# Cross-attention with routed LoRA and nearest-neighbour graph mixing

A Trainium2 kernel in raw Bass, and a series of changes to it. Each change is traced through the code, then its result is given.

The kernel runs four batches through routed LoRA, cross-attention and layer norm, then eight rounds of mixing points over a nearest-neighbour graph. `tile_order` lists the PSUM tiles of the batches and of the first round, once each, and Tensor, Act, Pool and Vector each walk that list and do their own share of a tile. Tile number n, counted from 0, lives in slot n % 4 of four 1024-column PSUM slots; `slot_full` says that Tensor has filled it, and the `read_by` table says which count marks it as read. Named semaphores order everything else: the high and low halves of each split operand, the DMA transfers, and the double-buffered `p_full` of the mixing rounds.

## The inputs

The reference program's inputs, by name, type and shape:

~~~text
x: float32 [4, 256, 512]
ctx_4096: float32 [4, 64, 512]
fside_BxSxS_0: float32 [4, 256, 256]
mask_BxS2_ik0: int32 [4, 64]
L0_xattn_lora_B: float32 [8, 512, 64]
L0_xattn_router_W: float32 [8, 512]
L0_xattn_router_b: float32 [8]
L1_xattn_Wq: float32 [512, 512]
L1_xattn_bq: float32 [512]
L1_xattn_Wk: float32 [512, 512]
L1_xattn_bk: float32 [512]
L1_xattn_Wv: float32 [512, 512]
L1_xattn_bv: float32 [512]
L1_xattn_Wo: float32 [512, 512]
L1_xattn_bo: float32 [512]
L1_xattn_ln_g: float32 [512]
L1_xattn_ln_b: float32 [512]
~~~

## The kernel

This version passes the check below. Parts that the changes do not touch are left out, as marked.

~~~python
from contextlib import ExitStack
import concourse.bass as bass
from concourse import mybir
ALU = mybir.AluOpType
ACT = mybir.ActivationFunctionType
F32 = mybir.dt.float32
F32R = mybir.dt.float32r
BF16 = mybir.dt.bfloat16
I32 = mybir.dt.int32
U32 = mybir.dt.uint32
AX_X = mybir.AxisListType.X
P = 128
B, S, H = 4, 256, 512
V = 64
NH, HD = 32, 16
NE, R = 8, 64
KC = H // P
ST = S // P
HC = P // HD
NBLK, LAYERS = 4, 2
TOPK = 8
SLOPE = 0.01
LORA_SCALE = 32.0 / R
QK_SCALE = HD ** -0.5
MASKED = -1e30
TAKEN = -2.0 ** 127
NAN_LIMIT = 1e4
LN_EPS = 1e-5
PART = 2 * HD
STACKED = 3 * PART + 4
SLOTS = 4
SLOT = 1024
def tile_order():
    order = [("square", 0, 0), ("distance", 0, 0), ("distance", 0, 1), ("lora_a", 0, 0), ("router", 0, 0),
             ("keys", 0, 0), ("mixed", 0, 0), ("update", 0, 0), ("values", 0, 0), ("query", 0, 0),
             ("rows", 0, 0), ("adjacency", 0, 0)]
    for b in range(B - 1):
        n = b + 1
        order += [("lora_a", n, 0), ("scores", b, 0), ("scores", b, 1), ("square", n, 0), ("router", n, 0),
                  ("scores", b, 2), ("scores", b, 3), ("mixed", n, 0), ("distance", n, 0), ("shift", b, 0),
                  ("update", n, 0), ("weights", b, 0), ("weights", b, 1)]
        order += [("output", b - 1, 0)] * (b > 0)
        order += [("weights", b, 2), ("distance", n, 1), ("attend", b, 0), ("weights", b, 3), ("query", n, 0),
                  ("attend", b, 1), ("rows", n, 0), ("adjacency", n, 0)]
    b = B - 1
    order += [("scores", b, i) for i in range(4)]
    order += [("wp", 0, 0), ("shift", b, 0), ("wp", 1, 0), ("spread", 0, 0), ("output", b - 1, 0),
              ("weights", b, 0), ("weights", b, 1), ("weights", b, 2), ("attend", b, 0), ("weights", b, 3),
              ("attend", b, 1), ("wp", 2, 0), ("spread", 1, 0), ("output", b, 0), ("spread", 2, 0),
              ("wp", 3, 0), ("spread", 3, 0)]
    return order
def xattn_graph_kernel(nc, xT, ctx, ctxT, mask, maskT, fsideT, lora_BT, router_WT, router_b,
                       WqT, bq_cols, WkT, bk_cols, WvT, bv, WoT, bo, ln_g, ln_b, out):
    order = tile_order()
    use_of = {key: n for n, key in enumerate(order)}
    stack = ExitStack()
    with stack:
        front = ExitStack()
        def sb(name, shape, dt=F32, where=stack):
            return where.enter_context(nc.sbuf_tensor(name, shape, dt))
        def sem(name):
            return stack.enter_context(nc.semaphore(name))
# ... lines 63 to 67 left out
        def fb(name, shape, dt=F32):
            return sb(name, shape, dt, front)
        def under(*tensors):
            with ExitStack() as early:
                return [sb(name, shape, dt, early) for name, shape, dt in tensors]
# ... lines 73 to 131 left out
        per_count = fb("per_count", [P, B])
        stats = fb("stats", [P, ST, 6])
        mean_var = fb("mean_var", [P, ST, 2])
        dev = fb("dev", [P, ST])
        rstd = fb("rstd", [P, ST])
        eps = fb("eps", [P, 1])
        top8 = fb("top8", [P, 2, TOPK])
        bq_col = fb("bq_col", [P, KC])
        bk_col = fb("bk_col", [P, KC])
        mask_col_i = fb("mask_col_i", [P, B], I32)
        mask_col = fb("mask_col", [P, B])
        front.close()
        with ExitStack() as early:
# ... lines 145 to 152 left out
        psum = [stack.enter_context(nc.psum_tensor(f"slot{k}", [P, SLOT], F32)) for k in range(SLOTS)]
        loads = {}
        def load_sem(name):
            loads[name] = sem(f"load_{name}")
            return loads[name]
# ... lines 158 to 203 left out
        inv_loaded = sem("inv_loaded")
        last_inv = sem("last_inv")
        att_ready = sem("att_ready")
        sq_ready = sem("sq_ready")
        raw_ready = sem("raw_ready")
        sum_ready = sem("sum_ready")
        mask_ready = sem("mask_ready")
        k_stored = sem("k_stored")
        k_stack_zero = sem("k_stack_zero")
        k_stack_ones = sem("k_stack_ones")
        k_stacked = sem("k_stacked")
        next_k_stacked = sem("next_k_stacked")
        q_stacked = sem("q_stacked")
        shift_stacked = sem("shift_stacked")
        vblk_consts = sem("vblk_consts")
        norm_ready = sem("norm_ready")
        near_ready = sem("near_ready")
        adj_ready = sem("adj_ready")
        var_ready = sem("var_ready")
        dev_ready = sem("dev_ready")
# ... lines 224 to 236 left out
        def slot(key):
            return psum[use_of[key] % SLOTS]
        u_slot = [psum[(len(order) + k) % SLOTS] for k in (0, 1)]
        y_slot = [psum[(len(order) + k) % SLOTS] for k in (2, 3)]
        def wait_full(eng, *key):
            n = use_of[key]
            eng.wait_ge(slot_full[n % SLOTS], n // SLOTS + 1)
        read_by = {
            "lora_a": (low_ready, lambda b, i: b + 1), "keys": (k_ready, lambda b, i: KC),
            "values": (v_ready, lambda b, i: 1), "square": (norm_ready, lambda b, i: b + 1),
            "router": (mix_ready, lambda b, i: ST * (b + 1)), "distance": (near_ready, lambda b, i: KC * b + 2 * i + 2),
            "mixed": (mixT_lo_ready, lambda b, i: b + 1), "update": (raw_ready, lambda b, i: b + 1),
            "query": (q_ready, lambda b, i: KC * (b + 1)), "rows": (row_ready, lambda b, i: b + 1),
            "scores": (shift_ready, lambda b, i: 4 * b + i + 1), "shift": (shift_lo, lambda b, i: b + 1),
            "weights": (prob_ready, lambda b, i: KC * b + i + 1), "attend": (att_read, lambda b, i: 3 * (2 * b + i + 1)),
            "adjacency": (adj_ready, lambda b, i: b + 1), "output": (sum_ready, lambda b, i: b + 1),
            "wp": (u_lo_ready, lambda b, i: b + 1), "spread": (points_ready, lambda b, i: b + 1),
        }
        def wait_read(eng, n):
            kind, b, i = order[n]
            done, count = read_by[kind]
            eng.wait_ge(done, count(b, i))
        def full(ins, *key):
            ins.then_inc(slot_full[use_of[key] % SLOTS], 1)
        def loaded(eng, name, count=1):
            eng.wait_ge(loads[name], 16 * count)
        def chain(eng, step):
            count = [0]
            def link(ins):
                count[0] += 1
                ins.then_inc(step, 1)
                eng.wait_ge(step, count[0])
            return link
        bounce = [nc.dram_tensor(f"{name}_bounce", (2 * B, 2, 4, 2 * S), F32, kind="Internal").ap()
                  for name in ("sums", "inv")]
        k_bounce = [nc.dram_tensor(f"k_{part}_bounce", (KC, P, B, V), F32, kind="Internal").ap()
                    for part in ("hi", "lo")]
        def stack_keys(eng, b):
            for part, which in enumerate((0, 1, 0)):
                for a in range(2):
                    row = PART * part + HD * a
                    src = k_bounce[which].rearrange("c (j a d) b v -> b a d (c j) v", a=2, d=HD)[b, a]
                    eng.dma_start(k_stack[row:row + HD, :, a, :].bitcast(F32), src)\
                       .then_inc(next_k_stacked if b else k_stacked, 16)
        def stack_queries(eng, part, q):
            for j in range(HC // 2):
                eng.dma_start(q_stack[PART * part:PART * (part + 1), j::HC // 2, :].bitcast(F32),
                              q[PART * j:PART * (j + 1)].bitcast(F32))\
                   .then_inc(q_stacked, 16)
        block = stack.enter_context(nc.Block())
        @block.sync
        def _(sp):
            def load(dst, src, name):
                sp.dma_start(dst, src).then_inc(loads[name], 16)
            def chunks(w):
                return w.rearrange("(c p) n -> p c n", p=P)
            def load_x(b):
                load(x_in[:], xT.rearrange("(c p) (b s) -> b p c s", p=P, b=B)[b], f"x{b}")
            def load_xyz(b):
                load(xyz[0:V, :], ctx[b], f"xyz{b}")
                load(xyz_n[0:V, :], ctx[b], f"xyz{b}")
# ... lines 298 to 330 left out
            def stack_all_queries(b):
                if b >= 1:
                    wait_full(sp, "weights", b - 1, KC - 1)
                sp.wait_ge(q_hi_ready, b + 1)
                stack_queries(sp, 0, q_hi)
                stack_queries(sp, 1, q_hi)
                sp.wait_ge(q_lo_ready, b + 1)
                stack_queries(sp, 2, q_lo)
# ... lines 339 to 370 left out
            for b in range(B):
                sp.wait_ge(points_ready, B * (NBLK * LAYERS - 1) + b + 1)
                sp.dma_start(out[b].rearrange("(c p) n -> p c n", p=P), points[:, b]).then_inc(stored, 16)
            sp.wait_ge(stored, 16 * B)
        @block.tensor
        def _(pe):
            def mm(dst, lhsT, rhs, start, stop):
                return pe.matmul(dst, lhsT, rhs, start=start, stop=stop, skip_group_check=True)
            pe.wait_ge(consts, 2)
            def split_product(ps, w_hi, w_lo, y_hi, y_lo):
                for c in range(KC):
                    for step, (w, y) in enumerate(((w_hi, y_hi), (w_lo, y_hi), (w_hi, y_lo))):
                        for k in range(KC):
                            last = mm(ps[:, c * S:(c + 1) * S], w[:, k, c * P:(c + 1) * P], y[:, k, :],
                                      step == 0 and k == 0, step == 2 and k == KC - 1)
                return last
            def output(b, ps):
                pe.wait_ge(att_ready, b + 1)
                loaded(pe, "wo")
                for t in range(ST):
                    for k in range(KC):
                        last = mm(ps[:, t * H:(t + 1) * H], attT[:, k, t * P:(t + 1) * P], wo[:, k, :],
                                  k == 0, k == KC - 1)
                return last
            def wp(ps, n, b, blk):
                pe.wait_ge(p_hi_ready, n + 1)
                pe.wait_ge(p_lo_ready, n + 1)
                for m in range(KC):
                    dst = ps[:, m * S:(m + 1) * S]
                    for step, (pp, ww) in enumerate(((p_hi, fs_hi), (p_lo, fs_hi), (p_hi, fs_lo))):
                        for k in range(ST):
                            last = mm(dst, pp[:, b, k * H + m * P:k * H + (m + 1) * P], ww[:, blk, k, :],
                                      step == 0 and k == 0, step == 2 and k == ST - 1)
                return last
            def spread(ps, n, b):
                for uu, ready in ((u_hi, u_hi_ready), (u_lo, u_lo_ready)):
                    pe.wait_ge(ready, n + 1)
                    for o in range(ST):
                        for m in range(KC):
                            last = mm(ps[:, o * H:(o + 1) * H], uu[:, b % 2, m, o * P:(o + 1) * P],
                                      adj[:, b, m, :], uu is u_hi and m == 0, uu is u_lo and m == KC - 1)
                return last
            for key in order:
# ... lines 414 to 462 left out
                elif kind == "query":
                    pe.wait_ge(x1_lo_ready, b + 1)
                    pe.wait_ge(wq_lo_ready, 1)
                    last = split_product(ps, wq_hi, wq_lo, x1_hi, x1_lo)
# ... lines 467 to 484 left out
                elif kind == "weights":
                    pe.wait_ge(k_stack_ones, 1)
                    pe.wait_ge(k_stacked, 6 * 16)
                    if b >= 1:
                        pe.wait_ge(next_k_stacked, 6 * 16 * b)
                    pe.wait_ge(q_stacked, 3 * (HC // 2) * 16 * (b + 1))
                    pe.wait_ge(shift_stacked, 16 * (b + 1))
                    for j in range(4):
# ... lines 493 to 519 left out
                elif kind == "spread":
                    pe.wait_ge(adj_ready, b + 1)
                    last = spread(ps, b, b)
                full(last, *key)
            def all_batches(n, blk):
                def free_y(n):
                    pe.wait_ge(points_ready, n - 1)
                def wp_batch(b):
                    wp(u_slot[b % 2], n + b, b, blk).then_inc(wp_done, 1)
                def spread_batch(b):
                    free_y(n + b)
                    spread(y_slot[b % 2], n + b, b).then_inc(mix_done, 1)
                wp_batch(0)
                wp_batch(1)
# ... lines 534 to 546 left out
        def _(act):
# ... lines 548 to 553 left out
            def flat(x, pattern="p c n -> p (c n)"):
                return x[:].rearrange(pattern)
            def split_p(n, b):
                act.activation(p_hi[:, b, :], p_full[:, b % 2, :], ACT.Copy).then_inc(p_hi_ready, 1)
            def value_blocks(b):
# ... lines 559 to 561 left out
                else:
                    wait_full(act, "attend", b - 1, 1)
                lo = (b % 2) * V
                src = v_rows[lo:lo + V, b // 2].rearrange("p (j a i d) -> p j a i d", a=2, i=2, d=HD)
                dst = v_blk[:].rearrange("p (j a) n -> p j a n", a=2)
                for a in range(2):
                    for half in range(2):
                        col = 32 * a + HD * half
                        act.activation(dst[half * V:(half + 1) * V, :, a, col:col + HD], src[:, :, a, half],
                                       ACT.Copy)\
                           .then_inc(vblk_ready, 1)
            def split_x1(b):
                if b >= 1:
                    wait_full(act, "query", b - 1, 0)
                act.wait_ge(x1_ready, b + 1)
                act.activation(flat(x1_hi), flat(x1), ACT.Copy).then_inc(x1_hi_ready, 1)
            def deviation(b):
                if b == 0:
                    act.wait_ge(dve_consts, 4)
                act.wait_ge(var_ready, b + 1)
                act.activation(dev[:], mean_var[:, :, 1], ACT.Sqrt, bias=eps[:]).then_inc(dev_ready, 1)
            def keep_u(ps, b):
                act.activation(u_hi[:, b % 2].rearrange("p m o -> p (m o)"), ps[:], ACT.Copy)\
                   .then_inc(u_hi_ready, 1)
            def next_p(n, b):
                act.wait_ge(p_full_ready, n + B + b + 1)
                split_p(n, b)
            def split_first_p(b):
                act.wait_ge(p_full_ready, b + 1)
                split_p(b, b)
            for key in order:
                kind, b, i = key
                ps = slot(key)
                if kind == "lora_a":
                    if b >= 1:
                        wait_full(act, "router", b - 1, 0)
                    wait_full(act, *key)
                    act.activation(low[:], ps[0:R + NE, 0:S], ACT.Copy).then_inc(low_ready, 1)
# ... lines 600 to 605 left out
                elif kind == "square":
                    loaded(act, f"xyz{b}", 2)
                    if b >= 1:
                        wait_full(act, "square", b - 1, 0)
                    act.activation(xyz_sq[:], xyz[0:V, :], ACT.Square).then_inc(sq_ready, 1)
                    wait_full(act, *key)
# ... lines 612 to 618 left out
                elif kind == "mixed":
                    if b >= 1:
                        wait_full(act, "update", b - 1, 0)
                    wait_full(act, *key)
                    act.activation(flat(mixT_hi), ps[:], ACT.Copy).then_inc(mixT_ready, 1)
# ... lines 624 to 629 left out
                elif kind == "query":
                    if b >= 1:
                        wait_full(act, "weights", b - 1, KC - 1)
                    else:
                        loaded(act, "bq")
# ... lines 635 to 639 left out
                    act.activation(flat(q_hi), flat(q_full), ACT.Copy).then_inc(q_hi_ready, 1)
                elif kind == "shift":
                    if b >= 1:
                        wait_full(act, "weights", b - 1, KC - 1)
                    wait_full(act, *key)
                    act.activation(shiftT[0:NH, :], ps[0:NH, 0:S], ACT.Copy).then_inc(shift_hi, 1)
                    value_blocks(b)
                elif kind == "weights":
                    if i == 2:
                        if b + 1 < B:
                            split_x1(b + 1)
                        if b >= 1:
                            deviation(b - 1)
                    if b == 0 and i == 0:
                        act.wait_ge(mask_ready, 1)
                    if 4 * b + i >= 2:
                        bb, ii = divmod(4 * b + i - 2, 4)
                        wait_full(act, "attend", bb, ii // 2)
                    wait_full(act, *key)
                    act.activation(probT[:, i % 2, :], ps[:], ACT.Exp, bias=mask_col[:, b:b + 1],
                                   scale=QK_SCALE).then_inc(prob_ready, 1)
                    if key == ("weights", B - 2, KC - 1):
                        loaded(act, "fs")
                        act.activation(flat(fs_hi, "p k c o -> p (k c o)"), flat(fs_raw, "p k c o -> p (k c o)"),
                                       ACT.Copy).then_inc(fs_hi_ready, 1)
                    if key == ("weights", B - 1, KC - 1):
                        split_first_p(2)
                elif key == ("scores", B - 1, 0):
                    split_first_p(0)
                    split_first_p(1)
                elif kind == "wp":
                    wait_full(act, *key)
                    keep_u(ps, b)
                elif kind == "output" and b == B - 1:
                    deviation(B - 1)
                    split_first_p(B - 1)
                    next_p(0, 0)
                    next_p(0, 1)
                elif kind == "spread" and b >= 2:
                    next_p(0, b)
                elif kind == "attend":
                    if 2 * b + i >= 1:
                        act.wait_ge(sums_stored, 16 * (2 * b + i))
                    if i == 0:
                        wait_full(act, "update", min(b + 1, B - 1), 0)
                        if b >= 1:
                            wait_full(act, "output", b - 1, 0)
                    wait_full(act, *key)
                    act.activation(sums[V:2 * V, :], ps[V:2 * V, :], ACT.Copy).then_inc(att_read, 1)
# ... lines 689 to 692 left out
                elif kind == "adjacency":
                    wait_full(act, *key)
                    act.activation(adj[:, b].rearrange("p m n -> p (m n)"), ps[:].bitcast(BF16), ACT.Copy)\
                       .then_inc(adj_ready, 1)
            def blocks(n, last=False):
                def keep_next_u(b):
                    act.wait_ge(wp_done, n + b + 1 - B)
                    keep_u(u_slot[b % 2], b)
                keep_next_u(0)
                keep_next_u(1)
                for b in range(B):
                    if not last:
                        next_p(n, b)
                    if b + 2 < B:
                        keep_next_u(b + 2)
# ... lines 708 to 711 left out
        def _(pool):
# ... lines 713 to 725 left out
            for first in (3 * PART, 3 * PART + 2):
                link(pool.affine_select(out=parity[:], in_=parity[:], compare_op=ALU.not_equal, fill=1.0, base=-first,
                                        pattern=[[-1, 2]], channel_multiplier=1))
            def key_blocks(b):
                if b >= 1:
                    wait_full(pool, "scores", b - 1, 3)
                for c in range(KC):
                    pool.tensor_tensor(k_blk_hi[:, c],
                                       kT_hi[:, c, b * V:(b + 1) * V].bitcast(F32).unsqueeze(1)
                                       .broadcast_to([P, HC, V]),
                                       diag[:].unsqueeze(2).broadcast_to([P, HC, V]), ALU.mult)\
                        .then_inc(kblk_ready, 1)
            def low_part(lo, full, hi, ready):
                pool.tensor_tensor(lo, full, hi.bitcast(F32), ALU.subtract).then_inc(ready, 1)
            def split_p(b):
                low_part(p_lo[:, b, :], p_full[:, b % 2, :], p_hi[:, b, :], p_lo_ready)
            def split_x1(b):
                wait_full(pool, "query", b - 1, 0)
                pool.wait_ge(q_stacked, 3 * (HC // 2) * 16 * b)
                pool.wait_ge(x1_hi_ready, b + 1)
                low_part(x1_lo[:], x1[:], x1_hi[:], x1_lo_ready)
            def gain_and_offset(b):
                loaded(pool, "ln", 2)
                pool.wait_ge(normed, ST * (b + 1))
                pts = points[:, b]
                link(pool.tensor_tensor(pts, pts, g_all[:].unsqueeze(1).broadcast_to([P, ST, H]), ALU.mult))
                pool.tensor_tensor(pts, pts, b_all[:].unsqueeze(1).broadcast_to([P, ST, H]), ALU.add)\
                    .then_inc(ln_ready, 1)
            for key in order:
                kind, b, i = key
                if kind == "keys":
                    pool.wait_ge(loraB_hi_ready, 1)
                    low_part(loraB_lo[:], loraB_raw[:], loraB_hi[:], loraB_lo_ready)
# ... lines 759 to 768 left out
                elif kind == "values":
                    pool.wait_ge(wq_hi_ready, 1)
                    low_part(wq_lo[:], wq_raw[:], wq_hi[:], wq_lo_ready)
                    pool.wait_ge(k_hi_ready, 1)
                    low_part(kT_lo[:], k_full[:], kT_hi[:], k_lo_ready)
                    wait_full(pool, *key)
                    pool.memset(k_stack[:].bitcast(F32), 0.0).then_inc(k_stack_zero, 1)
                    key_blocks(0)
                elif kind == "query":
                    pool.wait_ge(q_hi_ready, b + 1)
                    low_part(q_lo[:], q_full[:], q_hi[:], q_lo_ready)
                    if b >= 1:
                        wait_full(pool, "weights", b - 1, KC - 1)
                        stack_keys(pool, b)
                elif kind == "weights":
                    if i == 2 and b + 1 < B:
                        split_x1(b + 1)
                    if i == 2 and 1 <= b < B - 1:
                        gain_and_offset(b - 1)
                    if i == 3 and b + 1 < B:
                        key_blocks(b + 1)
            pool.wait_ge(p_hi_ready, 3)
            split_p(2)
            with pool.Fori(1, NBLK * LAYERS) as it:
                for b in range(B):
                    pool.wait_ge(p_hi_ready, it * B + b + 1)
                    split_p(b)
        @block.vector
        def _(dve):
# ... lines 798 to 800 left out
            dve.memset(xyz[V:V + 1, :], 1.0).then_inc(dve_consts, 1)
            dve.memset(eps[:], LN_EPS).then_inc(dve_consts, 1)
            loaded(dve, "mask_col", 2)
            dve.tensor_scalar(mask_col[:], mask_col_i[:], 0.0, MASKED, ALU.is_equal, ALU.mult).then_inc(mask_ready, 1)
# ... lines 805 to 807 left out
            link(dve.tensor_tensor(a_tmp, parts[:, :, 0:2], parts[:, :, 2:4], ALU.add))
            dve.tensor_tensor(a_router[:, :, 0:R], a_tmp[:, :, 0], a_tmp[:, :, 1], ALU.add).then_inc(a_ready, 1)
            def leaky(b):
                pts = points[:, b].rearrange("p c n -> p (c n)")
                dve.scalar_tensor_tensor(p_full[:, b % 2, :], pts, SLOPE, pts, ALU.mult, ALU.max)\
                   .then_inc(p_full_ready, 1)
            def activate(b):
                dve.wait_ge(ln_ready, b + 1)
                if b >= 2:
                    dve.wait_ge(p_lo_ready, b - 1)
                leaky(b)
            def nearest(b, i):
                for j in range(2):
                    n = 2 * i + j
                    tile = slot(("distance", b, i))[:, j * H:(j + 1) * H]
                    if j == 0:
                        wait_full(dve, "distance", b, i)
                        if i == 0 and b >= 1:
                            wait_full(dve, "adjacency", b - 1, 0)
                    link(dve.max(top8[:, j], tile))
                    link(dve.match_replace(near_of[:, n], top8[:, j], tile, TAKEN))
                    own = ident_wide[:, (KC - 1 - n) * P:(2 * KC - 1 - n) * P]
                    dve.scalar_tensor_tensor(near_of[:, n], near_of[:, n], TAKEN, own, ALU.is_equal, ALU.add)\
                       .then_inc(near_ready, 1)
            def invert(b, i):
                k = 2 * b + i
                dve.wait_ge(sums_loaded, 16 * (k + 1))
                if k >= 1:
                    dve.wait_ge(inv_stored, 16 * k)
                dve.reciprocal(inv_out[:], sums_in[:]).then_inc(inv_ready, 1)
            def divide(b):
                dve.wait_ge(att_read, 6 * (b + 1))
                dve.wait_ge(inv_loaded, 32 * (b + 1) - 16 * (b == B - 1))
                dve.tensor_tensor(attT[:], attT[:], inv_sums[:], ALU.mult).then_inc(att_ready, 1)
            def add_rows(b, ps):
                pts = points[:, b]
                dve.wait_ge(row_ready, b + 1)
                dve.tensor_tensor(pts, pts, ps[:].rearrange("p (t n) -> p t n", t=ST), ALU.add)\
                   .then_inc(sum_ready, 1)
                dve.wait_ge(sum_ready, b + 1)
                for t in range(ST):
                    link(dve.bn_stats(stats[:, t], pts[:, t]))
                link(dve.bn_aggr(mean_var[:, 0], stats[:, 0]))
                dve.bn_aggr(mean_var[:, 1], stats[:, 1]).then_inc(var_ready, 1)
            def normalize(b):
                pts = points[:, b]
                dve.wait_ge(dev_ready, b + 1)
                link(dve.reciprocal(rstd[:], dev[:]))
                for t in range(ST):
                    dve.tensor_scalar(pts[:, t], pts[:, t], mean_var[:, t, 0:1], rstd[:, t:t + 1],
                                      ALU.subtract, ALU.mult).then_inc(normed, 1)
            def keep_u(ps, n, b):
                dve.wait_ge(u_hi_ready, n + 1)
                dve.tensor_tensor(u_lo[:, b % 2].rearrange("p m o -> p (m o)"), ps[:],
                                  u_hi[:, b % 2].rearrange("p m o -> p (m o)").bitcast(F32), ALU.subtract)\
                   .then_inc(u_lo_ready, 1)
            def update_points(ps, b):
                pts = points[:, b].rearrange("p c n -> p (c n)")
                dve.scalar_tensor_tensor(pts, ps[:], 1.0 / (TOPK + 1), pts, ALU.mult, ALU.add)\
                   .then_inc(points_ready, 1)
            def next_p(n, b):
                dve.wait_ge(points_ready, n + b + 1)
                dve.wait_ge(p_lo_ready, n + b + 3)
                leaky(b)
            def center(b):
                loaded(dve, "ln", 2)
                dve.wait_ge(var_ready, b + 1)
                for t in range(ST):
                    dve.scalar_tensor_tensor(points[:, b, t], points[:, b, t], mean_var[:, t, 0:1], g_all[:],
                                             ALU.subtract, ALU.mult).then_inc(normed, 1)
            def scale(b):
                dve.wait_ge(dev_ready, b + 1)
                link(dve.reciprocal(rstd[:], dev[:]))
                dve.wait_ge(normed, ST * (b + 1))
                if b == B - 2:
                    dve.wait_ge(ln_ready, b)
                for t in range(ST):
                    last = dve.scalar_tensor_tensor(points[:, b, t], points[:, b, t], rstd[:, t:t + 1], b_all[:],
                                                    ALU.mult, ALU.add)
                last.then_inc(ln_ready, 1)
            def split_p(b):
                dve.wait_ge(p_hi_ready, b + 1)
                dve.tensor_tensor(p_lo[:, b, :], p_full[:, b % 2, :], p_hi[:, b, :].bitcast(F32), ALU.subtract)\
                   .then_inc(p_lo_ready, 1)
            def fill_masked():
# ... lines 893 to 907 left out
                link(last)
                dve.tensor_tensor(k_full[:], k_full[:], k_part[:], ALU.add).then_inc(k_filled, 1)
            for key in order:
                kind, b, i = key
# ... lines 912 to 920 left out
                elif kind == "router":
# ... lines 922 to 926 left out
                    def per_row(x):
                        return x.unsqueeze(2).broadcast_to([P, ST, NE])
# ... lines 929 to 931 left out
                    link(dve.tensor_reduce(top, lg[:], AX_X, ALU.max))
                    dve.tensor_tensor(lgs[:], lg[:], per_row(top), ALU.subtract).then_inc(lgs_ready, 1)
                    dve.wait_ge(lge_ready, b + 1)
                    link(dve.tensor_reduce(total, lge[:], AX_X, ALU.add))
# ... lines 936 to 950 left out
                elif kind == "update":
# ... lines 952 to 958 left out
                    if b >= 1:
                        wait_full(dve, "rows", b - 1, 0)
                        dve.wait_ge(x1_lo_ready, b)
                    y = x1[:].rearrange("p c s -> p (c s)")
                    link(dve.tensor_scalar(scratch[:], raw, 0.0, NAN_LIMIT, ALU.max, ALU.min))
                    link(dve.tensor_scalar(y, raw, 0.0, -NAN_LIMIT, ALU.min, ALU.max))
                    link(dve.tensor_tensor(y, y, scratch[:], ALU.add))
                    finite = scratch[:].bitcast(U32)
                    link(dve.tensor_scalar(finite, raw, 0.0, 0.0, ALU.mult, ALU.is_equal))
                    dve.copy_predicated(y, finite, raw).then_inc(x1_ready, 1)
                    if b == 0:
                        dve.wait_ge(x1_hi_ready, 1)
                        dve.tensor_tensor(x1_lo[:], x1[:], x1_hi[:].bitcast(F32), ALU.subtract).then_inc(x1_lo_ready, 1)
                        dve.wait_ge(k_stack_zero, 1)
                        for a in range(2):
                            last = dve.tensor_copy(k_stack[3 * PART:STACKED, :, a, :],
                                                   parity[3 * PART:STACKED, a:a + 1].unsqueeze(2)
                                                   .broadcast_to([4, NH // 2, V]))
                        last.then_inc(k_stack_ones, 1)
                elif kind == "rows":
                    if b == 0:
                        loaded(dve, "bo")
                    wait_full(dve, *key)
                    dve.tensor_tensor(points[:, b], ps[:].rearrange("p (t n) -> p t n", t=ST),
                                      bo_all[:].unsqueeze(1).broadcast_to([P, ST, H]), ALU.add)\
                       .then_inc(row_ready, 1)
                elif kind == "scores":
                    if (b, i) == (B - 1, 0):
                        wait_full(dve, "adjacency", B - 1, 0)
                        activate(0)
                        activate(1)
                    if i == 0 and b >= 1:
                        wait_full(dve, "shift", b - 1, 0)
                    wait_full(dve, *key)
                    pairs = shift[:, i // 2].rearrange("p (a j) -> p j a", a=2)[:, HC * (i % 2):HC * (i % 2 + 1)]
                    dve.tensor_reduce(pairs, ps[:].rearrange("p (j a v) -> p j a v", a=2, v=V),
                                      AX_X, ALU.max, negate=True).then_inc(shift_ready, 1)
                elif kind == "shift":
                    dve.wait_ge(shift_hi, b + 1)
                    dve.tensor_tensor(shiftT[NH:2 * NH, :], ps[0:NH, 0:S], shiftT[0:NH, :].bitcast(F32),
                                      ALU.subtract).then_inc(shift_lo, 1)
                    if b + 1 < B:
                        nearest(b + 1, 0)
                        if b >= 1:
                            divide(b - 1)
                elif key == ("attend", B - 1, 1):
                    invert(b, 0)
                    dve.wait_ge(att_ready, B - 1)
                    dve.wait_ge(att_read, 3 * (2 * b + i) + 1)
# ... lines 1008 to 1010 left out
                           .then_inc(last_inv, 1)
                    dve.wait_ge(last_inv, 2)
                    divide(b)
                elif kind == "attend" and i == 1:
                    invert(b, 0)
                elif kind == "output":
                    if b == B - 2:
                        divide(b)
                    wait_full(dve, *key)
                    add_rows(b, ps)
                    if b >= B - 2:
                        center(b)
                    if b == B - 1:
                        scale(b)
                        activate(b)
                        dve.wait_ge(p_lo_ready, 3)
                        split_p(b)
                        next_p(0, 0)
                        next_p(0, 1)
                elif kind == "wp":
                    keep_u(ps, b, b)
                elif kind == "spread":
                    wait_full(dve, *key)
                    update_points(ps, b)
                    if b >= 2:
                        next_p(0, b)
                elif kind == "weights" and i == 2 and b >= 1:
                    if b < B - 1:
                        normalize(b - 1)
                    else:
                        scale(b - 1)
                        activate(b - 1)
                elif key == ("query", B - 1, 0):
                    wait_full(dve, *key)
                    dve.wait_ge(fs_hi_ready, 1)
                    dve.tensor_tensor(fs_lo[:], fs_raw[:], fs_hi[:].bitcast(F32), ALU.subtract).then_inc(fs_lo_ready, 1)
                if key == ("scores", B - 1, 1):
                    dve.wait_ge(q_lo_ready, B)
                    split_p(0)
                if key == ("scores", B - 1, 3):
                    split_p(1)
                if kind == "scores" and i == 3 and b >= 1:
                    invert(b - 1, 1)
            def blocks(n, last=False):
                def keep_next_u(b):
                    keep_u(u_slot[b % 2], n + b, b)
                keep_next_u(0)
                keep_next_u(1)
                for b in range(B):
                    dve.wait_ge(mix_done, n + b + 1 - B)
                    update_points(y_slot[b % 2], b)
                    if not last:
                        next_p(n, b)
                    if b + 2 < B:
                        keep_next_u(b + 2)
# ... lines 1066 to 1068 left out
def kernel(**inputs):
# ... lines 1070 to 1092 left out
    args = [nc.dram_tensor(f"in_{k}", v.shape, mybir.dt.from_np(v.dtype), kind="ExternalInput").ap()
            for k, v in arrays.items()]
    out = nc.dram_tensor("out_points", (B, S, H), F32, kind="ExternalOutput").ap()
# ... lines 1096 to 1099 left out
~~~

## The check

Each version is built for the chip and then run in the instruction-level simulator with its race detector on. The run must end, and the outputs must be finite and agree with the reference within bounds. A version can fail by a data race (a PSUM bank conflict among them), a semaphore race, a deadlock, NaN or inf, wrong values, a read of memory that it has not written, or a refusal by the build. The simulator fills memory that was never written with NaN and refuses most reads of bytes that still belong to an earlier tile.

## Change 1, to the kernel above

~~~diff
--- before.py
+++ after.py
@@ -648,7 +648,7 @@
                     if i == 2:
                         if b + 1 < B:
                             split_x1(b + 1)
-                        if b >= 1:
+                        if b == B - 1:
                             deviation(b - 1)
                     if b == 0 and i == 0:
                         act.wait_ge(mask_ready, 1)
@@ -658,6 +658,8 @@
                     wait_full(act, *key)
                     act.activation(probT[:, i % 2, :], ps[:], ACT.Exp, bias=mask_col[:, b:b + 1],
                                    scale=QK_SCALE).then_inc(prob_ready, 1)
+                    if i == KC - 1 and 1 <= b < B - 1:
+                        deviation(b - 1)
                     if key == ("weights", B - 2, KC - 1):
                         loaded(act, "fs")
                         act.activation(flat(fs_hi, "p k c o -> p (k c o)"), flat(fs_raw, "p k c o -> p (k c o)"),
@@ -670,12 +672,14 @@
                 elif kind == "wp":
                     wait_full(act, *key)
                     keep_u(ps, b)
+                    if b == B - 1:
+                        next_p(0, 2)
                 elif kind == "output" and b == B - 1:
                     deviation(B - 1)
                     split_first_p(B - 1)
                     next_p(0, 0)
                     next_p(0, 1)
-                elif kind == "spread" and b >= 2:
+                elif kind == "spread" and b == B - 1:
                     next_p(0, b)
                 elif kind == "attend":
                     if 2 * b + i >= 1:
@@ -739,11 +743,6 @@
                 pool.tensor_tensor(lo, full, hi.bitcast(F32), ALU.subtract).then_inc(ready, 1)
             def split_p(b):
                 low_part(p_lo[:, b, :], p_full[:, b % 2, :], p_hi[:, b, :], p_lo_ready)
-            def split_x1(b):
-                wait_full(pool, "query", b - 1, 0)
-                pool.wait_ge(q_stacked, 3 * (HC // 2) * 16 * b)
-                pool.wait_ge(x1_hi_ready, b + 1)
-                low_part(x1_lo[:], x1[:], x1_hi[:], x1_lo_ready)
             def gain_and_offset(b):
                 loaded(pool, "ln", 2)
                 pool.wait_ge(normed, ST * (b + 1))
@@ -781,12 +780,10 @@
                         wait_full(pool, "weights", b - 1, KC - 1)
                         stack_keys(pool, b)
                 elif kind == "weights":
-                    if i == 2 and b + 1 < B:
-                        split_x1(b + 1)
-                    if i == 2 and 1 <= b < B - 1:
+                    if i == KC - 1 and b + 1 < B:
+                        key_blocks(b + 1)
+                    if i == KC - 1 and 1 <= b < B - 1:
                         gain_and_offset(b - 1)
-                    if i == 3 and b + 1 < B:
-                        key_blocks(b + 1)
             pool.wait_ge(p_hi_ready, 3)
             split_p(2)
             with pool.Fori(1, NBLK * LAYERS) as it:
@@ -966,9 +963,12 @@
                     finite = scratch[:].bitcast(U32)
                     link(dve.tensor_scalar(finite, raw, 0.0, 0.0, ALU.mult, ALU.is_equal))
                     dve.copy_predicated(y, finite, raw).then_inc(x1_ready, 1)
+                    if b >= 1:
+                        dve.wait_ge(q_stacked, 3 * (HC // 2) * 16 * b)
+                        wait_full(dve, "query", b - 1, 0)
+                    dve.wait_ge(x1_hi_ready, b + 1)
+                    dve.tensor_tensor(x1_lo[:], x1[:], x1_hi[:].bitcast(F32), ALU.subtract).then_inc(x1_lo_ready, 1)
                     if b == 0:
-                        dve.wait_ge(x1_hi_ready, 1)
-                        dve.tensor_tensor(x1_lo[:], x1[:], x1_hi[:].bitcast(F32), ALU.subtract).then_inc(x1_lo_ready, 1)
                         dve.wait_ge(k_stack_zero, 1)
                         for a in range(2):
                             last = dve.tensor_copy(k_stack[3 * PART:STACKED, :, a, :],
@@ -998,6 +998,8 @@
                     dve.tensor_tensor(shiftT[NH:2 * NH, :], ps[0:NH, 0:S], shiftT[0:NH, :].bitcast(F32),
                                       ALU.subtract).then_inc(shift_lo, 1)
                     if b + 1 < B:
+                        if b >= 1:
+                            invert(b - 1, 1)
                         nearest(b + 1, 0)
                         if b >= 1:
                             divide(b - 1)
@@ -1029,17 +1031,18 @@
                         next_p(0, 1)
                 elif kind == "wp":
                     keep_u(ps, b, b)
+                    if b == B - 1:
+                        next_p(0, 2)
                 elif kind == "spread":
                     wait_full(dve, *key)
                     update_points(ps, b)
-                    if b >= 2:
+                    if b == B - 1:
                         next_p(0, b)
-                elif kind == "weights" and i == 2 and b >= 1:
-                    if b < B - 1:
-                        normalize(b - 1)
-                    else:
-                        scale(b - 1)
-                        activate(b - 1)
+                elif kind == "weights" and i == KC - 1 and 1 <= b < B - 1:
+                    normalize(b - 1)
+                elif key == ("weights", B - 1, 2):
+                    scale(b - 1)
+                    activate(b - 1)
                 elif key == ("query", B - 1, 0):
                     wait_full(dve, *key)
                     dve.wait_ge(fs_hi_ready, 1)
@@ -1049,7 +1052,6 @@
                     split_p(0)
                 if key == ("scores", B - 1, 3):
                     split_p(1)
-                if kind == "scores" and i == 3 and b >= 1:
                     invert(b - 1, 1)
             def blocks(n, last=False):
                 def keep_next_u(b):
~~~

The change moves the `x1_lo` subtraction for later batches from Pool to Vector, shifts calls of `deviation`, `normalize`, `gain_and_offset` and `invert` to other tiles, puts `key_blocks` ahead of `gain_and_offset`, and issues `next_p(0, 2)` after the last `wp`. Two things are to be checked: whether Act can reach `split_x1` while Vector waits on `x1_hi_ready` in `update`, and whether `invert(b - 1, 1)` runs once per batch, before `divide(b - 1)`.

Act calls `split_x1(b + 1)` first in its `("weights", b, 2)` branch, so after `update` only the `Exp` of `("weights", b, 0)` and `("weights", b, 1)` stand before it. For batch 0 those are tiles 23 and 24, which take the slots of `mixed` (19) and `distance` (20). Vector raises `shift_lo` to 1 and, in `nearest(1, 0)`, `near_ready` to 6 in its `shift` branch at 21, ahead of `update` at 22. `copy_predicated` has raised `x1_ready` before the wait. `mixed` is marked by `mixT_lo_ready`, whose increment is in lines left out. Of what is printed, Act needs nothing from behind `x1_hi_ready`.

`invert(b - 1, 1)` stands in `shift` under `b + 1 < B` and `b >= 1`, so it runs for b = 1 and 2, ahead of `divide(b - 1)` in that branch. Batch 2's call stands under `("scores", B - 1, 3)`, tile 80, and `divide(2)` is at tile 85. With `invert(b, 0)` at the `attend` tiles, the values of `k` run 0 to 6, each once.

Both engines issue `next_p(0, 2)` after `keep_u` of the last `wp`, so `p_full_ready` 7 means batch 2 and 8 means batch 3.

Verdict: it passes the check.

Result: the version passed the check.

## Change 2, on top of change 1

~~~diff
--- before.py
+++ after.py
@@ -32,18 +32,17 @@
 SLOT = 1024
 def tile_order():
     order = [("square", 0, 0), ("distance", 0, 0), ("distance", 0, 1), ("lora_a", 0, 0), ("router", 0, 0),
-             ("keys", 0, 0), ("mixed", 0, 0), ("update", 0, 0), ("values", 0, 0), ("query", 0, 0),
-             ("rows", 0, 0), ("adjacency", 0, 0)]
+             ("keys", 0, 0), ("mixed", 0, 0), ("update", 0, 0), ("values", 0, 0), ("query", 0, 0)]
     for b in range(B - 1):
         n = b + 1
-        order += [("lora_a", n, 0), ("scores", b, 0), ("scores", b, 1), ("square", n, 0), ("router", n, 0),
-                  ("scores", b, 2), ("scores", b, 3), ("mixed", n, 0), ("distance", n, 0), ("shift", b, 0),
-                  ("update", n, 0), ("weights", b, 0), ("weights", b, 1)]
+        order += [("rows", b, 0), ("adjacency", b, 0), ("lora_a", n, 0), ("scores", b, 0), ("scores", b, 1),
+                  ("square", n, 0), ("router", n, 0), ("scores", b, 2), ("scores", b, 3), ("distance", n, 0),
+                  ("mixed", n, 0), ("shift", b, 0), ("update", n, 0), ("weights", b, 0), ("weights", b, 1)]
         order += [("output", b - 1, 0)] * (b > 0)
         order += [("weights", b, 2), ("distance", n, 1), ("attend", b, 0), ("weights", b, 3), ("query", n, 0),
-                  ("attend", b, 1), ("rows", n, 0), ("adjacency", n, 0)]
+                  ("attend", b, 1)]
     b = B - 1
-    order += [("scores", b, i) for i in range(4)]
+    order += [("rows", b, 0), ("adjacency", b, 0)] + [("scores", b, i) for i in range(4)]
     order += [("wp", 0, 0), ("shift", b, 0), ("wp", 1, 0), ("spread", 0, 0), ("output", b - 1, 0),
               ("weights", b, 0), ("weights", b, 1), ("weights", b, 2), ("attend", b, 0), ("weights", b, 3),
               ("attend", b, 1), ("wp", 2, 0), ("spread", 1, 0), ("output", b, 0), ("spread", 2, 0),
@@ -743,6 +742,11 @@
                 pool.tensor_tensor(lo, full, hi.bitcast(F32), ALU.subtract).then_inc(ready, 1)
             def split_p(b):
                 low_part(p_lo[:, b, :], p_full[:, b % 2, :], p_hi[:, b, :], p_lo_ready)
+            def split_x1(b):
+                wait_full(pool, "query", b - 1, 0)
+                pool.wait_ge(q_stacked, 3 * (HC // 2) * 16 * b)
+                pool.wait_ge(x1_hi_ready, b + 1)
+                low_part(x1_lo[:], x1[:], x1_hi[:], x1_lo_ready)
             def gain_and_offset(b):
                 loaded(pool, "ln", 2)
                 pool.wait_ge(normed, ST * (b + 1))
~~~

The change reorders `tile_order`, placing `rows` and `adjacency` at the head of their own batch and `distance` before `mixed`, and defines an uncalled `split_x1` on Pool. Two things are to be checked: whether every tile's previous slot occupant is read without needing that tile or a later one, and whether `adjacency` of batch `b` still precedes the wait in `nearest(b + 1, 0)`.

`rows` and `adjacency` of a batch closed one stretch of the list and now open the next, so they keep positions 10 and 11, 31 and 32, 53 and 54, 75 and 76. Only `distance` and `mixed` trade places, at 19/20, 40/41 and 62/63. Tile 19 now follows `square` at 15 and tile 20 follows `router` at 16, both earlier in every engine's walk.

Tile 23, `("weights", 0, 0)`, now needs `near_ready` 6. `nearest(1, 0)` raises it in Vector's `shift` branch after `shift_hi` 1, which needs tile 21, and after tiles 11 and 19 are full. Tile 24 needs `mixed` read, by `mixT_lo_ready` 2, whose increment is in lines left out; the printed part of Act's `mixed` branch waits for tiles 7 and 20. In later batches `invert(b - 1, 1)` comes first, on the sums of an `attend` tile such as 30, below 44. As far as the lines are printed, each occupant is read without its successor.

`adjacency` stands at 11, 32 and 54, and `nearest(b + 1, 0)` runs in `shift` at 21, 42 and 64. Its wait is on an earlier tile. The uncalled `split_x1` issues nothing.

Verdict: it passes the check.

Result: the version passed the check.

## Change 3, to the kernel above

~~~diff
--- before.py
+++ after.py
@@ -781,12 +781,10 @@
                         wait_full(pool, "weights", b - 1, KC - 1)
                         stack_keys(pool, b)
                 elif kind == "weights":
-                    if i == 2 and b + 1 < B:
-                        split_x1(b + 1)
-                    if i == 2 and 1 <= b < B - 1:
+                    if i == KC - 1 and b + 1 < B:
+                        key_blocks(b + 1)
+                    if i == KC - 1 and 1 <= b < B - 1:
                         gain_and_offset(b - 1)
-                    if i == 3 and b + 1 < B:
-                        key_blocks(b + 1)
             pool.wait_ge(p_hi_ready, 3)
             split_p(2)
             with pool.Fori(1, NBLK * LAYERS) as it:
@@ -966,9 +964,12 @@
                     finite = scratch[:].bitcast(U32)
                     link(dve.tensor_scalar(finite, raw, 0.0, 0.0, ALU.mult, ALU.is_equal))
                     dve.copy_predicated(y, finite, raw).then_inc(x1_ready, 1)
+                    if b >= 1:
+                        dve.wait_ge(q_stacked, 3 * (HC // 2) * 16 * b)
+                        wait_full(dve, "query", b - 1, 0)
+                    dve.wait_ge(x1_hi_ready, b + 1)
+                    dve.tensor_tensor(x1_lo[:], x1[:], x1_hi[:].bitcast(F32), ALU.subtract).then_inc(x1_lo_ready, 1)
                     if b == 0:
-                        dve.wait_ge(x1_hi_ready, 1)
-                        dve.tensor_tensor(x1_lo[:], x1[:], x1_hi[:].bitcast(F32), ALU.subtract).then_inc(x1_lo_ready, 1)
                         dve.wait_ge(k_stack_zero, 1)
                         for a in range(2):
                             last = dve.tensor_copy(k_stack[3 * PART:STACKED, :, a, :],
~~~

The change computes `x1_lo` for the later batches on Vector inside `update`, as for batch 0, instead of on Pool, and runs Pool's `key_blocks` and then `gain_and_offset` at the last `weights` tile. Two things are to be checked: whether Act can reach `split_x1` while Vector waits on `x1_hi_ready`, and whether the waits on `q_stacked` and `query` protect the bytes of `x1_lo` before Vector writes them.

Vector enters `update` of batch 2 at tile 43. Act reaches `split_x1(2)` at the head of `("weights", 1, 2)`, after the `Exp` of tiles 44 and 45. Those tiles take the slots of `mixed` (40) and `distance` (41), and `nearest(2, 0)` raised `near_ready` to 10 in Vector's `shift` branch at 42; the increment of `mixT_lo_ready`, which marks `mixed`, is in lines left out. Act's own `attend` wait there is for tile 30. `x1_ready` is raised by `copy_predicated` before Vector waits, so Act can supply `x1_hi_ready`.

In the printed lines Tensor reads `x1_lo` only in `query`, in the third step of `split_product`. `wait_full(dve, "query", b - 1, 0)` follows that tile's last matmul, and matmuls complete in program order by the Trainium skill's "TensorE: Matmul & The Clock Gate". The `q_stacked` wait, 192 per batch, covers all twelve query transfers at 16 each. Pool's `split_x1` has no printed caller left, so in the printed lines Vector alone writes `x1_lo` and raises `x1_lo_ready` once per batch.

On Pool, `key_blocks(b + 1)` waits for `("scores", b, 3)`, and `gain_and_offset(b - 1)` for `normed` from the `weights` tile before.

Verdict: it passes the check.

Result: the version passed the check.

## Change 4, on top of change 3

~~~diff
--- before.py
+++ after.py
@@ -32,18 +32,17 @@
 SLOT = 1024
 def tile_order():
     order = [("square", 0, 0), ("distance", 0, 0), ("distance", 0, 1), ("lora_a", 0, 0), ("router", 0, 0),
-             ("keys", 0, 0), ("mixed", 0, 0), ("update", 0, 0), ("values", 0, 0), ("query", 0, 0),
-             ("rows", 0, 0), ("adjacency", 0, 0)]
+             ("keys", 0, 0), ("mixed", 0, 0), ("update", 0, 0), ("values", 0, 0), ("query", 0, 0)]
     for b in range(B - 1):
         n = b + 1
-        order += [("lora_a", n, 0), ("scores", b, 0), ("scores", b, 1), ("square", n, 0), ("router", n, 0),
-                  ("scores", b, 2), ("scores", b, 3), ("mixed", n, 0), ("distance", n, 0), ("shift", b, 0),
-                  ("update", n, 0), ("weights", b, 0), ("weights", b, 1)]
+        order += [("lora_a", n, 0), ("scores", b, 0), ("square", n, 0), ("router", n, 0), ("scores", b, 1),
+                  ("scores", b, 2), ("scores", b, 3), ("distance", n, 0), ("mixed", n, 0), ("rows", b, 0),
+                  ("adjacency", b, 0), ("shift", b, 0), ("update", n, 0), ("weights", b, 0), ("weights", b, 1)]
         order += [("output", b - 1, 0)] * (b > 0)
         order += [("weights", b, 2), ("distance", n, 1), ("attend", b, 0), ("weights", b, 3), ("query", n, 0),
-                  ("attend", b, 1), ("rows", n, 0), ("adjacency", n, 0)]
+                  ("attend", b, 1)]
     b = B - 1
-    order += [("scores", b, i) for i in range(4)]
+    order += [("rows", b, 0), ("adjacency", b, 0)] + [("scores", b, i) for i in range(4)]
     order += [("wp", 0, 0), ("shift", b, 0), ("wp", 1, 0), ("spread", 0, 0), ("output", b - 1, 0),
               ("weights", b, 0), ("weights", b, 1), ("weights", b, 2), ("attend", b, 0), ("weights", b, 3),
               ("attend", b, 1), ("wp", 2, 0), ("spread", 1, 0), ("output", b, 0), ("spread", 2, 0),
@@ -670,12 +669,14 @@
                 elif kind == "wp":
                     wait_full(act, *key)
                     keep_u(ps, b)
+                    if b == B - 1:
+                        next_p(0, 2)
                 elif kind == "output" and b == B - 1:
                     deviation(B - 1)
                     split_first_p(B - 1)
                     next_p(0, 0)
                     next_p(0, 1)
-                elif kind == "spread" and b >= 2:
+                elif kind == "spread" and b == B - 1:
                     next_p(0, b)
                 elif kind == "attend":
                     if 2 * b + i >= 1:
@@ -1030,10 +1031,12 @@
                         next_p(0, 1)
                 elif kind == "wp":
                     keep_u(ps, b, b)
+                    if b == B - 1:
+                        next_p(0, 2)
                 elif kind == "spread":
                     wait_full(dve, *key)
                     update_points(ps, b)
-                    if b >= 2:
+                    if b == B - 1:
                         next_p(0, b)
                 elif kind == "weights" and i == 2 and b >= 1:
                     if b < B - 1:
~~~

The change reorders `tile_order`, moving `rows` and `adjacency` of batch `b` between `mixed` and `shift` in all but the last batch, and issues `next_p(0, 2)` after the last `wp`. Two things are to be checked: whether `p_full_ready` counts still match between Vector and Act around `next_p(0, 2)`, and whether the tile four places before `shift` is read without needing `shift` itself.

Four `activate` calls and the two `next_p` calls in `output` bring `p_full_ready` to 6. Vector's `next_p(0, 2)` after the last `wp` makes 7, and `spread` of batch 3 makes 8, since both engines now test `b == B - 1` there. Act waits for 7 and 8 at the same tiles, and its `keep_u`, which raises `u_hi_ready` to 4, precedes its `next_p(0, 2)`. The counts match.

`query` of batch 0 is tile 9, so the first iteration puts `("distance", 1, 0)` at 17, `mixed` at 18, `rows` at 19, `adjacency` at 20 and `shift` at 21. Tiles 17 and 21 share slot 1. Tile 17 counts as read at `near_ready` 4 * 1 + 2 = 6, and batch 0 accounts for 4.

The missing two come from `nearest(1, 0)`, which Vector calls in its `shift` branch after `dve.wait_ge(shift_hi, b + 1)`. Act raises `shift_hi` to 1 only after `wait_full` on tile 21, `slot_full[1]` at 6. Tensor holds tile 21 until `near_ready` is 6. Tensor waits for Vector, Vector for Act, and Act for Tensor.

Verdict: it deadlocks.

Result: the version deadlocked.

~~~text
DeadlockException: Deadlock detected!
simulate(): machine quiescent with 8 timeline(s) still parked — deadlock:
  Core 0: ACT waits for PE, PE waits for DVE, DVE waits for ACT.
  The program has branches, so an instruction said to be still to come may never run.
  Core 0: ACT is stuck at I-2011 (Activation, kernel.py:644): slot_full1 (Sem125) is 5 and must be >= 6. PE I-490 (Matmult, kernel.py:483) would add 1, but comes 2 instructions after I-488, where PE is stuck; 19 more instructions would add to it.
  Core 0: PE is stuck at I-488 (EventSemaphore, just before kernel.py:483): near_ready (Sem183) is 4 and must be >= 6. DVE I-2547 (TensorScalarPtr, kernel.py:829) would add 1, but comes 4 instructions after I-2540, where DVE is stuck; 11 more instructions would add to it.
[cut]
~~~

## Change 5, on top of change 2

~~~diff
--- before.py
+++ after.py
@@ -134,6 +134,7 @@
         dev = fb("dev", [P, ST])
         rstd = fb("rstd", [P, ST])
         eps = fb("eps", [P, 1])
+        warm = fb("warm", [P, 1])
         top8 = fb("top8", [P, 2, TOPK])
         bq_col = fb("bq_col", [P, KC])
         bk_col = fb("bk_col", [P, KC])
@@ -206,6 +207,7 @@
         sq_ready = sem("sq_ready")
         raw_ready = sem("raw_ready")
         sum_ready = sem("sum_ready")
+        half_output = sem("half_output")
         mask_ready = sem("mask_ready")
         k_stored = sem("k_stored")
         k_stack_zero = sem("k_stack_zero")
@@ -248,7 +250,7 @@
             "query": (q_ready, lambda b, i: KC * (b + 1)), "rows": (row_ready, lambda b, i: b + 1),
             "scores": (shift_ready, lambda b, i: 4 * b + i + 1), "shift": (shift_lo, lambda b, i: b + 1),
             "weights": (prob_ready, lambda b, i: KC * b + i + 1), "attend": (att_read, lambda b, i: 3 * (2 * b + i + 1)),
-            "adjacency": (adj_ready, lambda b, i: b + 1), "output": (sum_ready, lambda b, i: b + 1),
+            "adjacency": (adj_ready, lambda b, i: b + 1), "output": (sum_ready, lambda b, i: ST * (b + 1)),
             "wp": (u_lo_ready, lambda b, i: b + 1), "spread": (points_ready, lambda b, i: b + 1),
         }
         def wait_read(eng, n):
@@ -390,6 +392,8 @@
                     for k in range(KC):
                         last = mm(ps[:, t * H:(t + 1) * H], attT[:, k, t * P:(t + 1) * P], wo[:, k, :],
                                   k == 0, k == KC - 1)
+                    if b == B - 1 and t == 0:
+                        last.then_inc(half_output, 1)
                 return last
             def wp(ps, n, b, blk):
                 pe.wait_ge(p_hi_ready, n + 1)
@@ -577,7 +581,9 @@
             def deviation(b):
                 if b == 0:
                     act.wait_ge(dve_consts, 4)
-                act.wait_ge(var_ready, b + 1)
+                if b == B - 1:
+                    act.activation(warm[:], eps[:], ACT.Sqrt)
+                act.wait_ge(var_ready, ST * (b + 1))
                 act.activation(dev[:], mean_var[:, :, 1], ACT.Sqrt, bias=eps[:]).then_inc(dev_ready, 1)
             def keep_u(ps, b):
                 act.activation(u_hi[:, b % 2].rearrange("p m o -> p (m o)"), ps[:], ACT.Copy)\
@@ -742,11 +748,6 @@
                 pool.tensor_tensor(lo, full, hi.bitcast(F32), ALU.subtract).then_inc(ready, 1)
             def split_p(b):
                 low_part(p_lo[:, b, :], p_full[:, b % 2, :], p_hi[:, b, :], p_lo_ready)
-            def split_x1(b):
-                wait_full(pool, "query", b - 1, 0)
-                pool.wait_ge(q_stacked, 3 * (HC // 2) * 16 * b)
-                pool.wait_ge(x1_hi_ready, b + 1)
-                low_part(x1_lo[:], x1[:], x1_hi[:], x1_lo_ready)
             def gain_and_offset(b):
                 loaded(pool, "ln", 2)
                 pool.wait_ge(normed, ST * (b + 1))
@@ -841,15 +842,17 @@
                 dve.wait_ge(inv_loaded, 32 * (b + 1) - 16 * (b == B - 1))
                 dve.tensor_tensor(attT[:], attT[:], inv_sums[:], ALU.mult).then_inc(att_ready, 1)
             def add_rows(b, ps):
-                pts = points[:, b]
                 dve.wait_ge(row_ready, b + 1)
-                dve.tensor_tensor(pts, pts, ps[:].rearrange("p (t n) -> p t n", t=ST), ALU.add)\
-                   .then_inc(sum_ready, 1)
-                dve.wait_ge(sum_ready, b + 1)
                 for t in range(ST):
-                    link(dve.bn_stats(stats[:, t], pts[:, t]))
-                link(dve.bn_aggr(mean_var[:, 0], stats[:, 0]))
-                dve.bn_aggr(mean_var[:, 1], stats[:, 1]).then_inc(var_ready, 1)
+                    if b == B - 1 and t == 0:
+                        dve.wait_ge(half_output, 1)
+                    else:
+                        wait_full(dve, "output", b, 0)
+                    pts = points[:, b, t]
+                    dve.tensor_tensor(pts, pts, ps[:, t * H:(t + 1) * H], ALU.add).then_inc(sum_ready, 1)
+                    dve.wait_ge(sum_ready, ST * b + t + 1)
+                    link(dve.bn_stats(stats[:, t], pts))
+                    dve.bn_aggr(mean_var[:, t], stats[:, t]).then_inc(var_ready, 1)
             def normalize(b):
                 pts = points[:, b]
                 dve.wait_ge(dev_ready, b + 1)
@@ -872,7 +875,7 @@
                 leaky(b)
             def center(b):
                 loaded(dve, "ln", 2)
-                dve.wait_ge(var_ready, b + 1)
+                dve.wait_ge(var_ready, ST * (b + 1))
                 for t in range(ST):
                     dve.scalar_tensor_tensor(points[:, b, t], points[:, b, t], mean_var[:, t, 0:1], g_all[:],
                                              ALU.subtract, ALU.mult).then_inc(normed, 1)
@@ -990,7 +993,6 @@
                     if (b, i) == (B - 1, 0):
                         wait_full(dve, "adjacency", B - 1, 0)
                         activate(0)
-                        activate(1)
                     if i == 0 and b >= 1:
                         wait_full(dve, "shift", b - 1, 0)
                     wait_full(dve, *key)
@@ -1020,9 +1022,6 @@
                 elif kind == "attend" and i == 1:
                     invert(b, 0)
                 elif kind == "output":
-                    if b == B - 2:
-                        divide(b)
-                    wait_full(dve, *key)
                     add_rows(b, ps)
                     if b >= B - 2:
                         center(b)
@@ -1038,6 +1037,8 @@
                     if b == B - 1:
                         next_p(0, 2)
                 elif kind == "spread":
+                    if b == 0:
+                        divide(B - 2)
                     wait_full(dve, *key)
                     update_points(ps, b)
                     if b == B - 1:
@@ -1051,9 +1052,11 @@
                     wait_full(dve, *key)
                     dve.wait_ge(fs_hi_ready, 1)
                     dve.tensor_tensor(fs_lo[:], fs_raw[:], fs_hi[:].bitcast(F32), ALU.subtract).then_inc(fs_lo_ready, 1)
-                if key == ("scores", B - 1, 1):
+                if key == ("scores", B - 1, 0):
                     dve.wait_ge(q_lo_ready, B)
                     split_p(0)
+                if key == ("scores", B - 1, 1):
+                    activate(1)
                 if key == ("scores", B - 1, 3):
                     split_p(1)
                     invert(b - 1, 1)
~~~

The change makes `add_rows` work per half with `half_output`, adds a warming `Sqrt` into `warm`, and moves `divide(B - 2)`, `activate(1)` and `split_p(0)`. Two things are to be checked: whether Vector's first-half read is separate from Tensor's second-half writes, with `sum_ready` and `var_ready` counts agreeing everywhere, and whether Act waiting in `split_first_p(1)` blocks nothing that Vector needs before `activate(1)`.

Each half of `output` is `ps[:, t * H:(t + 1) * H]`, 512 fp32, one bank by the Trainium skill's "PSUM — Partial Sum Buffer", and a slot is two banks. `half_output` rides on the last matmul of `t == 0` in batch 3, so Vector reads a finished bank while Tensor fills the other. Every other half waits by `wait_full`. `sum_ready` rises twice per batch, and `read_by` asks for 2, 4, 6, 8. Each `bn_aggr` raises `var_ready`, and `deviation` and `center` ask for `ST * (b + 1)`.

Act waits in `split_first_p(1)` at tile 77 for `p_full_ready` 2. Vector's `split_p(0)` needs `p_hi_ready` 1, raised just before by `split_first_p(0)`, and `q_lo_ready` 4, from Pool's `query` branch at tile 73. Tile 78 takes the slot of `("attend", 2, 1)`, 74, which Act's walk has passed. Vector therefore reaches `activate(1)` and frees Act.

`divide(2)`, now at tile 84, follows `invert(2, 1)` at 80 and precedes `output` of batch 2 at 85, which waits for `att_ready` 3.

Verdict: it passes the check.

Result: the version passed the check.
